# A change to a kernel

A Trainium2 kernel in raw Bass. Each change is traced through the code before it is run; then its result is given, and at the end why.

## The inputs

From the reference program:

~~~python
kernel_name = 'mk_gnn_preln_d4_gnn_r16_819a9d'
~~~

The reference program's inputs, by name, type and shape:

~~~text
x: float32 [6250, 96]
src: int32 [100000]
dst: int32 [100000]
edge_attr_32: float32 [100000, 32]
edge_type_8: int32 [100000]
L0_gnn_We: float32 [32, 96]
L0_gnn_be: float32 [96]
L0_gnn_W1: float32 [96, 96]
L0_gnn_b1: float32 [96]
L0_gnn_W2: float32 [96, 96]
L0_gnn_b2: float32 [96]
L0_gnn_gamma: float32 [96]
L0_gnn_beta: float32 [96]
L1_gnn_t_emb: float32 [1, 384]
L1_gnn_W1: float32 [96, 96]
L1_gnn_b1: float32 [96]
L1_gnn_W2: float32 [96, 96]
L1_gnn_b2: float32 [96]
L1_gnn_We: float32 [384, 96]
L1_gnn_be: float32 [96]
L2_gnn_weights: float32 [2, 8, 8, 12, 12]
L2_gnn_loop_w: float32 [2, 96, 96]
L2_gnn_bias: float32 [2, 96]
~~~

## The kernel

This version passes the check below. Parts that the changes do not touch are left out, as marked.

~~~python
import concourse.bass as bass
# ... lines 2 to 8 stand in the diff
N, D, E = 6250, 96, 100000
NB = -(-N // P)
LAST = N - (NB - 1) * P
W = NB * D
ED = 32
RELS, BASES = 8, 8
SUB = D // BASES
T_DIM = 384
STEPS = 10
# ... lines 18 to 21 left out
ECP = EC + 1
CH = 71
NCH = EC // CH
assert NCH * CH == EC and NCH % 2 == 1
# ... lines 26 to 28 left out
assert MCH * MC == EC and MCH % RING_S == RING_S - 1
GT = 8
SLOTS = 4
T = 832
assert T >= E // P + NB and T % (GT * SLOTS) == 0
ROUNDS = T // (GT * SLOTS)
PADT = GT
GROUPS = T // GT
RW = 4 + D
RS = D + 1
SW = 2
BANK = 512
CB = BANK // D
# ... lines 42 to 50 left out
assert KN * KC == ECP and KN % 2 == 1
# ... lines 52 to 54 left out
assert QN == 17 and QL == 3 * MC + 1 and QC * SG <= 512
assert SG * SB == NB and SG == 7
GC = SB * P
CELLS = NB * SG
PAIRS = 1152
PAIR_RING = 6
LAG = 2
PHASES = ((4, 192), (8, 576), (12, T))
TAKE = PAIRS // 3
assert E // P + NB + (SG - 1) * NB <= PAIRS and sum(r for r, _ in PHASES) + LAG == ROUNDS
assert (ROUNDS - LAG) * SLOTS * 2 * PAIR_RING == PAIRS and CELLS % 2 == 1
assert all(t >= min(T, 2 * PAIR_RING * SLOTS * sum(r for r, _ in PHASES[:i + 1])) for i, (_, t) in enumerate(PHASES))
# ... lines 67 to 71 left out
class Count:
# ... lines 73 to 77 left out
    def enter(self, i, per):
        self.kept.append((self.value, per))
        self.value = self.value + i * per
        self.at = self.value
    def leave(self, trips):
        before, per = self.kept.pop()
        self.value = before + per * trips
def build(nc, x, src, dst, edge_attr_32, edge_type_8, L0_gnn_We, L0_gnn_be, L0_gnn_W1, L0_gnn_b1,
# ... lines 86 to 88 left out
    with ctx:
        ctx.enter_context(nc.allow_non_contiguous_dma("small weights, transposed on the way"))
        def sb(name, shape, dt=F32):
            return ctx.enter_context(nc.sbuf_tensor(name, shape, dt))
        def sem(name):
            return ctx.enter_context(nc.semaphore(name))
        rec_dst = nc.dram_tensor("rec_dst", (P * T, RW), I32).ap()
        rec_src = nc.dram_tensor("rec_src", (P * T, SW), I32).ap()
# ... lines 97 to 101 left out
        counts = nc.dram_tensor("edge_counts", (SG, P, NB * GC), U8).ap()
        counts_T = nc.dram_tensor("edge_counts_T", (SG, P, NB * GC), U8).ap()
        cell_dram = nc.dram_tensor("pairs_at_cell_end", (NB, SG), I32).ap()
        rec_dst_rows = rec_dst.rearrange("(p t) w -> p (t w)", p=P)
        rec_src_rows = rec_src.rearrange("(p t) w -> p (t w)", p=P)
        xs = sb("x_residual", [P, W])
        h = sb("h", [P, W])
        acc = sb("edge_sums", [P, W])
        tab = sb("own_term", [P, W])
        hT_whole = sb("h_transposed", [P, NB * P])
        hT = hT_whole[0:D, :]
        tile_rows = sb("table_rows_of_tiles", [P, 2 * T], I32)
        row_src, row_rel = tile_rows[:, 0:T], tile_rows[:, T:2 * T]
        src_col = sb("source_column", [P, T])
        by_src = tile_rows[:, :].rearrange("p (t w) -> p t w", w=SW)
        loc_dst = sb("place_of_target", [P, T])
        tiles_dst = sb("block_of_tile_dst", [1, T + 2 * PADT], I32)
        record_row = sb("record_row", [P, ECP], I32)
# ... lines 120 to 122 left out
        def halves(a, lo, n):
            return a[:, lo:lo + (n + 1) // 2].bitcast(BF16)[:, 0:n]
        def work(k, dt=F32):
            whole, k = (tab, k) if k < 6 else (hT_whole, k)
            lo = k * ECP if k < 6 else (k - 6) * ECP
            v = whole[:, lo:lo + ECP]
            return v.bitcast(dt) if dt != F32 else v
        assert 6 * ECP <= W and 2 * ECP <= NB * P
        ints = {"src": work(0, I32), "dst": work(1, I32), "type": work(2, I32)}
        blk = {"src": work(3), "dst": work(4)}
        cum, eq, pos_f = work(5), work(6, I32), work(7)
        zero_row = acc[:, 0:ECP]
        blk_d, blk_s, grp = halves(tab, 4301, ECP), halves(tab, ECP, ECP), halves(tab, ECP + 391, ECP)
        of_group = halves(tab, 2 * ECP, ECP * SG).rearrange("p (c g) -> p c g", g=SG)
        assert 2 * ECP + ECP * SG // 2 <= 4301 and 4301 + ECP // 2 <= W and 391 * 2 == ECP
        rows = sb("rows", [P, SLOTS, GT, RS])
        flat = rows[:, :, :, :].rearrange("p s t w -> p (s t w)")
        low, high = flat[:, 0:ECP].bitcast(I32), flat[:, ECP:2 * ECP].bitcast(I32)
        low_t, high_t = hT_whole[:, 0:ECP].bitcast(I32), hT_whole[:, ECP:2 * ECP].bitcast(I32)
        cell_counts = hT_whole[0:NB, 0:SG * ECP].rearrange("p (g c) -> p g c", g=SG)
        ends_hi = halves(acc, 0, SG * ECP)[0:NB, :].rearrange("p (g c) -> p g c", g=SG)
        ends_lo = halves(flat, 0, SG * ECP)[0:NB, :].rearrange("p (g c) -> p g c", g=SG)
        block_T = halves(hT_whole, 0, QC * P)
        same = [halves(hT_whole, QC * P // 2 + i * BANK // 2, BANK) for i in range(3)]
        at_sel = QC * P // 2 + 3 * BANK // 2
        picked = hT_whole[:, at_sel:at_sel + QC * SG].rearrange("p (c g) -> p c g", g=SG)
        place_f = hT_whole[:, at_sel + QC * SG:at_sel + QC * (SG + 1)]
        place_i = hT_whole[:, at_sel + QC * (SG + 1):at_sel + QC * (SG + 2)].bitcast(I32)
        place_h = hT_whole[:, at_sel + QC * (SG + 2):at_sel + QC * (SG + 3)].bitcast(I32)
        assert SG * ECP <= NB * P and at_sel + QC * (SG + 3) <= NB * P
        onehot = sb("onehot", [P, 2, GT * P])
        idx_st = sb("staged_rows", [P, SLOTS, GT], I32)
        rec_in = sb("records_in", [P, SLOTS, GT, RW], I32)
        rec_flat = rec_in[:, :, :, :].rearrange("p s t w -> p (s t w)").bitcast(F32)
        ea_in = rec_flat[:, 0:RING_S * MC * ED].rearrange("p (s w) -> p s w", s=RING_S)
        ZW = RW * T // ZEROS
        zeros = rec_flat[:, RING_S * MC * ED:RING_S * MC * ED + ZW]
        block_rows = halves(rec_flat, RING_S * MC * ED + ZW, SG * P)
        assert ZW * ZEROS == RW * T and ZW >= ECP and RING_S * MC * ED + ZW + SG * P // 2 <= SLOTS * GT * RW
        STAGE = 4736
        stage_flat = sb("staged_records", [P, STAGE])
        stage = stage_flat[:, 0:RING_S * MC * RW].bitcast(I32).rearrange("p (s c w) -> p s c w", s=RING_S, c=MC)
        stage_src = stage_flat[:, 0:2 * CH * SW].bitcast(I32).rearrange("p (s c w) -> p s c w", s=2, c=CH)
        stage_pos_flat = sb("staged_record_rows", [P, 2 * CH], I32)
# ... lines 167 to 170 left out
        def bytes_of(a, lo, n, dt):
            size = 2 if dt == F16 else 1 if dt == F8 else 4
            return a[:, lo // 4:(lo + n * size) // 4].bitcast(dt) if dt != F32 else a[:, lo // 4:lo // 4 + n]
        stage_f = stage_flat
        one_pair = (GC + P) * 2
        code_oh = [bytes_of(stage_f, i * one_pair, GC, F16) for i in range(PAIR_RING)]
        place_oh = [bytes_of(stage_f, i * one_pair + GC * 2, P, F16) for i in range(PAIR_RING)]
        cell_st = [bytes_of(stage_f, PAIR_RING * one_pair + i * GC, GC, F8) for i in range(SG)]
        assert PAIR_RING * one_pair + SG * GC <= STAGE * 4
        idx_all = hT_whole[:, 0:4 * T].bitcast(I32).rearrange("p (t w) -> p t w", w=4)
        at_ge = 4 * T
        cell_ge = halves(hT_whole, at_ge, SG * TAKE)[0:NB, :].rearrange("p (g k) -> p g k", g=SG)
# ... lines 183 to 190 stand in the diff
        turn_in = bytes_of(stage_f, rel_bytes, SG * GC, F8)
        turn_out = bytes_of(stage_f, rel_bytes + SG * GC, SG * GC, F8)
        assert rel_bytes + 2 * SG * GC <= STAGE * 4 and RING_S * MC * RW <= STAGE
        over = sb("over_16", [P, CELLS])
        slot_bytes = SB * GC
        slots = [bytes_of(hT_whole, i * slot_bytes, slot_bytes, F8) for i in range(4)] \
            + [bytes_of(stage_f, i * slot_bytes, slot_bytes, F8) for i in range(3)]
        assert 3 * slot_bytes <= STAGE * 4
        z = tab[:, :].bitcast(F16).rearrange("p (b f) -> p b f", f=2 * D)
# ... lines 200 to 203 left out
        before = sb("before", [P, P])
        upto = sb("upto", [NB, NB])
        places = sb("places", [P, GT * P])
        tile_no = src_col[0:NB, :]
        tile_ge = onehot[0:NB, 0, 0:T]
        of_block = halves(onehot[:, :, :].rearrange("p s w -> p (s w)"), 0, 2 * KC * NB).rearrange(
            "p (s c b) -> p s c b", s=2, c=KC)
        ident16 = sb("ident_16", [P, P], BF16)
        after = sb("after", [P, 4 * P], BF16)
        blk_no = sb("block_numbers", [P, NB], BF16)
        grp_no = sb("group_numbers", [P, SG], BF16)
        part_no = sb("partition_number", [P, 1])
# ... lines 216 to 221 stand in the diff
        cell_pairs = sb("cell_pairs", [NB, SG])
        cell_i = sb("cell_int", [NB, SG], I32)
        cell_lim = sb("cell_limit", [NB, SG])
        pair_w = sb("pair_weights", [NB, 2, P], BF16)
        col_no = sb("column_numbers", [P, GC], F16)
        feat_max = sb("feature_max", [P, 2, D])
        feat_col = sb("feature_scale", [D, 2])
        feat_b = sb("feature_scale_b", [D, P])
# ... lines 230 to 251 left out
        tot_i = sb("tot_i", [P, NB], I32)
# ... lines 253 to 255 left out
        totT_i = sb("totT_i", [NB, 1], I32)
        endT = sb("endT", [NB, 1])
        deg = {"dst": sb("deg_dst", [P, NB]), "src": sb("deg_src", [P, NB])}
# ... lines 259 to 267 left out
        hist_room = onehot[:, :, :].rearrange("p s w -> p (s w)").bitcast(mybir.dt.bfloat16)
        oh_loc = hist_room[:, 0:2 * MC * P].rearrange("p (s c n) -> p s c n", s=2, c=MC)
        oh_blk = hist_room[:, 2 * MC * P:2 * MC * (P + NB)].rearrange("p (s c b) -> p s c b", s=2, c=MC)
        place_no = sb("place_no", [P, P], F16)
# ... lines 272 to 274 left out
        flag = sb("flag", [1, 1], I32)
        f1 = sb("L3_factor", [P, NB])
        f2 = sb("L3_last_factor", [P, NB])
        psum = ctx.enter_context(nc.psum_tensor("bank", [P, 8 * BANK], F32))
        banks = [psum[:, i * BANK:(i + 1) * BANK] for i in range(8)]
        wide = banks[0:4]
        tbank, pbank, part = banks[0:2], banks[2:4], banks[4:8]
        cell_sums = psum[:, :].rearrange("p (b n) -> p b n", n=BANK)
        HALF = GC // 2
        def tile_sum(g, j):
            return wide[2 * (g % 2) + j // 4][:, (j % 4) * D:(j % 4 + 1) * D]
        count_bank, same_bank, place_bank = banks[0:2], banks[0:2], banks[7]
        edge_T, edge_out = banks[6], (banks[4], banks[5], banks[3])
# ... lines 288 to 343 left out
        pair_ready = sem("pair_ready")
        pairs_done = sem("pairs_done")
        cells_free = sem("cells_free")
        cell_kept = sem("cell_kept")
        cell_out = [sem(f"cell_out{i}") for i in range(SG)]
        sums_kept = sem("sums_kept")
# ... lines 350 to 369 left out
        pe_begun = sem("pe_begun")
# ... lines 371 to 375 left out
        rows_free = sem("rows_free")
# ... lines 377 to 414 left out
        def by_node(s, lo=0, hi=NB):
# ... lines 416 to 424 left out
        def values_of(eng, a, lo, n, least, most):
            return nc.values_load_multi_w_load_instructions(
                a[0:1, bass.ds(lo, n)], engines=(eng.engine,), min_val=least, max_val=most,
                skip_runtime_bounds_check_because="the tables are bounded when they are made")[1]
        def limits_of(eng, a, lo, n, least, most):
            return nc.values_load_multi_w_load_instructions(
                a[0:1, bass.ds(lo, n)], engines=(eng.engine,), min_val=least, max_val=most)[1]
        block = ctx.enter_context(nc.Block())
        @block.sync
        def _(sp):
# ... lines 435 to 443 left out
            def load_ea(slot, at, read):
                if read is not None:
                    sp.wait_ge(ea_read, read)
                sp.dma_start(ea_in[:, slot, :], ea_cols[:, bass.ds(at, MC * ED)]).then_inc(ea_arrived[slot], 16)
# ... lines 448 to 466 left out
            for k in range(ZEROS):
                sp.dma_start(rec_dst_rows[:, k * ZW:(k + 1) * ZW], zeros.bitcast(I32)).then_inc(rec_zero, 16)
            for k in range(2):
                sp.dma_start(rec_src_rows[:, k * T:(k + 1) * T], zeros[:, 0:T].bitcast(I32)).then_inc(rec_zero, 16)
# ... lines 471 to 480 left out
            sp.dma_start(table_rows, tab[:, :]).then_inc(table_out, 16)
# ... lines 482 to 485 left out
            def load_records(G, g):
                sp.wait_ge(rec_free, G + 1)
                sp.dma_start(rec_in[:, g, :, :].rearrange("p t w -> p (t w)"),
                             rec_dst_rows[:, bass.ds(G * (GT * RW), GT * RW)]).then_inc(rec_arrived[g], 16)
            for g in range(SLOTS):
                load_records(g, g)
            lo = 0
            for i, (_, hi) in enumerate(PHASES):
                sp.dma_start(idx_all[:, lo:hi, :], rec_tiles[:, lo:hi, 0:4]).then_inc(idx_all_in[i], 16)
                lo = hi
# ... lines 496 to 498 left out
            def stage_rows(first, source):
                with sp.Fori(0, ROUNDS) as it:
                    for g in range(SLOTS):
                        sp.wait_ge(rows_free, ((first + it) * SLOTS + g + 1) * GT)
                        sp.dma_start(idx_st[:, g, :], source(it * (SLOTS * GT) + g * GT)).then_inc(idx_in[g], 16)
# ... lines 504 to 514 left out
            with sp.If(over_most == 0):
                def load_slots(n, source):
                    for c in range(SG):
# ... lines 518 to 522 left out
                        sp.dma_start(slots[c].bitcast(U8), source(c)).then_inc(counts_in[c], 16)
# ... lines 524 to 536 left out
            with sp.Else():
                for k in range(2):
                    sp.wait_ge(table_ready, 2 + k)
                    sp.dma_start(table_rows, tab[:, :]).then_inc(table_out, 16)
# ... lines 541 to 552 left out
                with sp.Fori(0, STEPS) as k:
                    sp.wait_ge(table_ready, k + 4)
                    sp.dma_start(table_rows, tab[:, :]).then_inc(table_out, 16)
# ... lines 556 to 561 left out
        def _(pool):
# ... lines 563 to 594 left out
            at = bass.IndirectOffsetOnAxis
# ... lines 596 to 610 left out
            def gather(g, source, index, width=D):
                for j in range(GT):
                    pool.indirect_dma_start(out=rows[:, g, j, 0:D], out_offset=None, in_=source,
                                            in_offset=at(ap=index(g, j), axis=0)).then_inc(gathered[g], 16)
            pool.wait_ge(table_out, 16)
            with pool.Fori(0, ROUNDS) as it:
                for g in range(SLOTS):
                    pool.wait_ge(rec_arrived[g], 16 * (it + 1))
                    pool.wait_ge(rows_free, (it * SLOTS + g + 1) * GT)
                    begin()
                    gather(g, table, lambda g, j: rec_in[:, g, j, 0:1])
            def gather_all(source, first):
                with pool.Fori(0, ROUNDS) as it:
                    for g in range(SLOTS):
                        pool.wait_ge(idx_in[g], (first - ROUNDS + it + 1) * 16)
# ... lines 626 to 662 left out
        def _(act):
# ... lines 664 to 684 left out
            def keep_same(at, columns):
                for j in range(-(-columns // 4)):
                    w = min(4, columns - 4 * j) * P
                    act.wait_ge(same_ps, at + j + 1)
# ... lines 689 to 702 left out
            def put_together(slot, at_col):
                nc.scalar.copy(stage[:, slot, :, 0:1], srow[:, bass.ds(at_col, MC)].unsqueeze(2))
                nc.scalar.copy(stage[:, slot, :, 1:2], rrow[:, bass.ds(at_col, MC)].unsqueeze(2))
                nc.scalar.copy(stage[:, slot, :, 2:3].bitcast(F32), dloc[:, bass.ds(at_col, MC)].unsqueeze(2))
                nc.scalar.copy(stage[:, slot, :, 3:4].bitcast(F32), sloc[:, bass.ds(at_col, MC)].unsqueeze(2))
                nc.scalar.copy(stage_pos[:, slot, :], record_row[:, bass.ds(at_col, MC)]).then_inc(staged, 1)
# ... lines 709 to 759 left out
            def keep_cells(row, parity):
                ends = limits_of(act, cell_ends, row * SG, SG, 1, PAIRS + PAIR_RING)
                for g in range(SG):
                    q = row * SG + g
                    at = 2 * ((parity + g) % 2)
                    cell = cell_sums[:, at:at + 2, 0:HALF]
                    act.wait_ge(pairs_done, ends[g])
                    act.wait_ge(cell_out[g], row * 16 + 16)
                    act.sem_inc(act_begun, 1)
                    nc.scalar.copy(cell_st[g].rearrange("p (b n) -> p b n", n=HALF), cell,
                                   saturate=False).then_inc(cell_kept, 1)
                    nc.scalar.activation(cell, cell, ACT.Relu, bias=minus[:, 0:1],
                                         accum_out=over[:, bass.ds(q, 1)]).then_inc(cells_free, 1)
                    act.wait_ge(cell_kept, q + 1)
                    act.dma_start(counts_T[g, :, bass.ds(row * GC, GC)], cell_st[g].bitcast(U8)).then_inc(cell_out[g], 16)
            with act.Fori(0, NB // 2) as i:
# ... lines 776 to 782 stand in the diff
            nc.scalar.copy(loc_dst[:, :], idx_all[:, :, 2].bitcast(F32)).then_inc(unpacked, 1)
            act.wait_ge(unpacked, 3)
            def keep_transposed(n):
                for q in range(NT):
                    act.wait_ge(hT_ps, n * NT + q + 1)
                    w = min(4, NB - 4 * q) * P
                    nc.scalar.copy(hT[:, q * BANK:q * BANK + w], tbank[q % 2][0:D, 0:w]).then_inc(hT_sb, 1)
            keep_transposed(0)
            for q in range(NT):
                w = min(4, NB - 4 * q) * P
                at_q = slice(q * BANK, q * BANK + w)
# ... lines 794 to 800 left out
            for q in range(NT):
                w = min(4, NB - 4 * q) * P
                at_q = slice(q * BANK, q * BANK + w)
# ... lines 804 to 810 left out
            def transform(l):
                keep_transposed(3 + l)
                for b in range(NB):
# ... lines 814 to 817 left out
                    lo = (tbank if r % 2 else pbank)[0]
                    nc.scalar.copy(rel_st[:, r % 2, 0:4 * D], lo[:, 0:4 * D]).then_inc(rel_a, 1)
            def silu():
                act.wait_ge(silu_in, 1)
                nc.scalar.activation(acc[:, :], tab[:, :], ACT.Sigmoid).then_inc(silu_out, 1)
            act.wait_ge(flag_ready, 1)
            over_most = act.value_load(flag[0:1, 0:1], min_val=0, max_val=1)
            with act.If(over_most == 0):
                def keep_dense(n):
                    act.wait_ge(sums_used, n + 1)
                    for j in range(SB):
                        act.wait_ge(bank_done, n * SB + SB + j + 1)
                        nc.scalar.copy(sums[:, j, :], banks[j][:, 0:2 * D]).then_inc(bank_free, 1)
                def load_turn(row):
                    act.dma_start(turn_in.rearrange("p (g n) -> p g n", g=SG).bitcast(U8),
                                  counts_T[:, :, bass.ds(row * GC, GC)].rearrange("g p n -> p g n")).then_inc(turn_in_done, 16)
                def keep_turned(row, more=True):
# ... lines 835 to 837 left out
                    for q in range(TURNS):
# ... lines 839 to 841 left out
                        nc.scalar.copy(turn_out[:, 4 * q * P:4 * q * P + m], banks[4 + q % 3][:, 0:m],
# ... lines 843 to 846 left out
                    act.dma_start(counts[:, :, bass.ds(row * GC, GC)].rearrange("g p n -> p g n"),
                                  turn_out.rearrange("p (g n) -> p g n", g=SG).bitcast(U8)).then_inc(turn_out_done, 16)
# ... lines 849 to 870 left out
            with act.Else():
# ... lines 872 to 878 left out
                def put_src(slot, at_col, waits):
# ... lines 880 to 883 left out
                    nc.scalar.copy(stage_pos_src[:, slot, :], record_row[:, bass.ds(at_col, CH)]).then_inc(s_staged, 1)
# ... lines 885 to 897 left out
        def _(pe):
            pe.sem_inc(rows_free, SLOTS * GT)
# ... lines 900 to 916 left out
            def sort_sums(k):
# ... lines 918 to 924 left out
                for half in range(2):
                    last = nc.tensor.matmul(part[half][0:1, 0:T // 2], ones[0:NB, 0:1],
                                            tile_ge[:, half * (T // 2):(half + 1) * (T // 2)], start=True, stop=True)
# ... lines 928 to 945 left out
            def find_places(number, columns):
                groups = -(-columns // 4)
                pe.wait_ge(block_T_ready, number + 1)
                def compare(j):
# ... lines 950 to 953 left out
                    nc.tensor.matmul(bank[:, 0:w * P], ident16[:, :], after[:, 0:w * P], start=True, stop=False,
                                     skip_group_check=True)
                    for k in range(w):
                        a = block_T[0:NB, (4 * j + k) * P:(4 * j + k + 1) * P]
                        last = nc.tensor.matmul(bank[:, k * P:(k + 1) * P], a, a, start=False, stop=True,
                                                skip_group_check=True)
# ... lines 960 to 985 left out
            for half in range(2):
                last = nc.tensor.matmul(part[half][0:1, 0:T // 2], ones[0:NB, 0:1],
                                        tile_ge[:, half * (T // 2):(half + 1) * (T // 2)], start=True, stop=True)
# ... lines 989 to 1013 left out
            pe.wait_ge(ends_ready, SG + 1)
            nc.tensor.matmul(tbank[1][0:NB, 0:1], upto[:, :], totT[:, :], start=True, stop=True).then_inc(endT_ready, 1)
            for i in range(3):
                pe.wait_ge(cell_ge_ready, i + 1)
                for k in range(3):
                    for g in range(SG):
                        a = cell_over_b[:, g, :] if k == 2 else pair_w[:, 1 if k == 1 and g == SG - 1 else 0, :]
                        last = nc.tensor.matmul(banks[k][:, 0:TAKE], a, cell_ge[:, g, :], start=(g == 0),
# ... lines 1022 to 1059 stand in the diff
            at_round = 0
            for rounds, _ in PHASES:
                with pe.Fori(0, rounds) as it:
                    for g in range(SLOTS):
                        message_sums(g, (it + (LAG + at_round)) * SLOTS + g)
                        pair_sums((it + at_round) * (SLOTS * 2 * PAIR_RING) + g * (2 * PAIR_RING))
                at_round += rounds
            def transpose_nodes(n, a):
                pe.wait_ge(hT_in, n + 1)
# ... lines 1069 to 1078 left out
            for q in range(NT):
                w = min(4, NB - 4 * q) * P
                at_q = slice(q * BANK, q * BANK + w)
# ... lines 1082 to 1108 left out
            def sum_slot(g, G):
                pe.wait_ge(onehot_ready, G + 1)
                pe.wait_ge(tile_added, G - GROUPS + 1)
                for j in range(GT):
                    nc.tensor.matmul(tile_sum(g, j), onehot[:, g % 2, j * P:(j + 1) * P], rows[:, g, j, 0:D],
                                     start=True, stop=True).then_inc(rows_free, 1)
# ... lines 1115 to 1120 left out
            def sum_edges(first):
                with pe.Fori(0, ROUNDS) as it:
                    sum_round(first + it)
            def transform(l):
# ... lines 1125 to 1127 left out
                for b in range(NB):
# ... lines 1129 to 1133 left out
                    for half in range(2):
                        last = nc.tensor.matmul(pair[half][:, 0:4 * D], hT[:, b * P:(b + 1) * P],
                                                rw[l][:, half * 4 * D:(half + 1) * 4 * D], start=True, stop=True)
# ... lines 1137 to 1141 left out
            with pe.If(over_most == 0):
                def dense(n, z0, cell):
                    for c in range(SG):
                        pe.wait_ge(z_ready, z0 + c + 1)
                        pe.wait_ge(counts_in[c], (n + 1) * 16)
                        for j in range(SB):
                            if c == 0:
                                pe.wait_ge(bank_free, n * SB + j + 1)
                            if c == 0 or j == 0:
                                pe.sem_inc(pe_begun, 1)
                            for i in range(SB):
                                at = cell(i, j)
                                last = nc.tensor.matmul(banks[j][:, 0:2 * D], slots[c][:, at:at + P],
# ... lines 1155 to 1160 left out
                def turn(row, g):
# ... lines 1162 to 1164 left out
                    for q in range(3 * g, min(TURNS, 3 * g + (3 if g < SLOTS - 1 else 4))):
                        if q >= 3:
                            pe.wait_ge(turn_kept, row * TURNS + q - 1)
                        pe.sem_inc(pe_begun, 1)
                        for b in range(4 * q, min(NB, 4 * q + 4)):
                            last = nc.tensor.matmul(banks[4 + q % 3][:, (b - 4 * q) * P:(b - 4 * q + 1) * P],
                                                    turn_in[:, b * P:(b + 1) * P], ident16[:, :], start=True, stop=True)
                        last.then_inc(turned, 1)
                    if g == SLOTS - 1:
                        pe.wait_ge(turn_kept, row * TURNS + TURNS + 1)
                        pe.sem_inc(pe_begun, 1)
                        for b in range(NB):
                            last = nc.tensor.matmul(banks[7][:, b:b + 1], turn_out[:, b * P:(b + 1) * P], ones_8[:, :],
                                                    start=False, stop=True, skip_group_check=True)
# ... lines 1179 to 1183 left out
                for k in range(2):
                    with pe.Fori(0, SG) as g:
                        dense(k * SG + g, k * SG, lambda i, j: j * GC + i * P)
                    transpose_nodes(1 + k, acc)
# ... lines 1188 to 1191 left out
                    if not k:
# ... lines 1193 to 1196 left out
                        nc.tensor.matmul(banks[7][:, 0:D], feat_b[:, :], ident[0:D, 0:D], start=True,
# ... lines 1198 to 1209 left out
            with pe.Else():
                for k in range(2):
                    transpose_nodes(1 + k, acc if k else h)
# ... lines 1213 to 1221 left out
                def count(slot, n, columns):
                    pe.wait_ge(hist_ready, n + 1)
                    for c in range(columns):
                        last = nc.tensor.matmul(pbank[0][:, 0:NB], oh_loc[:, slot, c, :], oh_blk[:, slot, c, :],
                                                start=False, stop=True, skip_group_check=True)
# ... lines 1227 to 1235 left out
        def _(dve):
            chain = Count(dve_step)
            def then(ins):
                chain.step(ins)
                dve.wait_ge(chain.sem, chain.value)
            V = nc.vector
            V.memset(ints["dst"][:, EC:ECP], 2 * NB * P)
            V.memset(ints["src"][:, EC:ECP], 2 * NB * P)
            V.memset(ints["type"][:, EC:ECP], 0).then_inc(edges_set, 1)
            V.memset(zeros, 0.0).then_inc(zeros_made, 1)
            V.memset(xs[:, (NB - 1) * D:W], 0.0)
            V.memset(we_diag[:, :], 0.0)
# ... lines 1248 to 1253 stand in the diff
            V.memset(rw[0][:, :], 0.0)
            V.memset(rw[1][:, :], 0.0)
            V.memset(stage_flat[:, 0:2 * RELS * D], 0.0).then_inc(memset_done, 1)
            def norm(number, relu_to):
                for b in range(NB):
                    V.bn_stats(stats[:, b, :], xs[:, b * D:(b + 1) * D]).then_inc(dve_step, 1)
                chain.value = chain.value + NB
                dve.wait_ge(dve_step, chain.value)
# ... lines 1262 to 1271 left out
            def places_and_blocks(key, loc, row):
                then(V.memset(blk[key][:, EC:ECP], 2.0 * NB))
                then(V.memset(loc[:, EC:ECP], 0.0))
                for lo, hi, n in ((0, EC, P), (EC, ECP, ER)):
                    a = ints[key][0:n, lo:hi]
                    then(V.tensor_scalar(low[0:n, lo:hi], a, P - 1, None, ALU.bitwise_and))
                    then(V.tensor_scalar(high[0:n, lo:hi], a, 7, None, ALU.logical_shift_right))
                    then(V.tensor_copy(blk[key][0:n, lo:hi], high[0:n, lo:hi]))
                    then(V.tensor_scalar(loc[0:n, lo:hi], low[0:n, lo:hi], 1.0, None, ALU.add))
                    if row is not None:
                        then(V.scalar_tensor_tensor(row[0:n, lo:hi], low[0:n, lo:hi], float(NB), high[0:n, lo:hi],
# ... lines 1283 to 1286 left out
            then(V.tensor_scalar(high_t, ints["dst"], 7, None, ALU.logical_shift_right))
            then(V.tensor_copy(blk_d, high_t))
            dve.sem_inc(blocks_ready, 1)
            then(V.tensor_scalar(low_t, ints["dst"], P - 1, None, ALU.bitwise_and))
            then(V.tensor_scalar(dloc[:, :], low_t, 1.0, None, ALU.add))
            then(V.tensor_scalar(high_t, ints["src"], 7, None, ALU.logical_shift_right))
            then(V.tensor_scalar(low_t, ints["src"], P - 1, None, ALU.bitwise_and))
            then(V.tensor_scalar(sloc[:, :], low_t, 1.0, None, ALU.add))
            then(V.scalar_tensor_tensor(srow[:, :], low_t, float(NB), high_t, ALU.mult, ALU.add))
            then(V.scalar_tensor_tensor(rrow[:, :], srow[:, :], float(RELS), ints["type"], ALU.mult, ALU.add))
            then(V.tensor_scalar(high_t, high_t, 37.0, None, ALU.mult))
            then(V.tensor_scalar(high_t, high_t, 8, None, ALU.logical_shift_right))
            then(V.tensor_copy(grp, high_t))
            then(V.tensor_tensor(of_group, grp_no[:, :].unsqueeze(1).broadcast_to([P, ECP, SG]),
                                 grp.unsqueeze(2).broadcast_to([P, ECP, SG]), ALU.is_equal))
            for i in range(KN):
                if i >= 2:
                    dve.wait_ge(of_block_used, i - 1)
                V.tensor_tensor(of_block[:, i % 2, :, :], blk_no[:, :].unsqueeze(1).broadcast_to([P, KC, NB]),
                                blk_d[:, i * KC:(i + 1) * KC].unsqueeze(2).broadcast_to([P, KC, NB]),
                                ALU.is_equal).then_inc(of_block_ready, 1)
# ... lines 1308 to 1310 left out
            then(V.tensor_scalar(totT_i[:, :], totT[:, :], float(P - 1), None, ALU.add))
            then(V.tensor_scalar(totT_i[:, :], totT_i[:, :], 7, None, ALU.logical_shift_right))
# ... lines 1313 to 1319 left out
            then(V.tensor_scalar(totT[:, :], totT[:, :], float(P), None, ALU.mult))
# ... lines 1321 to 1329 left out
            def block_columns(number, columns):
                dve.wait_ge(block_row_in, 16 * (number + 1))
                V.tensor_scalar(block_T[0:NB, 0:columns * P], block_T[0:NB, 0:columns * P], part_no[0:NB, 0:1], None,
                                ALU.is_equal).then_inc(block_T_ready, 1)
            def record_rows(number, columns, c0):
# ... lines 1335 to 1340 left out
                then(V.tensor_scalar(place_h[:, 0:n], place_i[:, 0:n], 7, None, ALU.logical_shift_right))
                then(V.tensor_scalar(place_i[:, 0:n], place_i[:, 0:n], P - 1, None, ALU.bitwise_and))
                V.scalar_tensor_tensor(record_row[:, c0:c0 + n], place_i[:, 0:n], float(T), place_h[:, 0:n], ALU.mult,
# ... lines 1344 to 1349 left out
            def block_of_tiles(number):
                dve.wait_ge(off_ready, number)
                then(V.memset(tiles_dst[:, :].bitcast(F32), 0.0))
                then(V.tensor_scalar(tiles_dst[:, :], tiles_dst[:, :], float(NB), None, ALU.add))
                for half in range(2):
                    lo = PADT + half * (T // 2)
                    then(V.tensor_scalar(tiles_dst[0:1, lo:lo + T // 2], part[half][0:1, 0:T // 2], float(NB - 1), None, ALU.min))
                dve.sem_inc(tiles_known, 1)
            def sort(key):
                for b in range(NB):
                    then(V.tensor_scalar(cum, blk[key], float(b), 0.0, ALU.is_equal, ALU.add,
# ... lines 1361 to 1363 left out
                then(V.tensor_scalar(totT_i[:, :], tbank[0][0:NB, 0:1], float(P - 1), None, ALU.add))
                then(V.tensor_scalar(totT_i[:, :], totT_i[:, :], 7, None, ALU.logical_shift_right))
                then(V.tensor_scalar(totT[:, :], totT_i[:, :], 1.0, None, ALU.max))
                dve.sem_inc(tilesT_ready, 1)
                then(V.tensor_scalar(tot_i[:, :], pbank[0][:, 0:NB], float(P - 1), None, ALU.add))
                then(V.tensor_scalar(tot_i[:, :], tot_i[:, :], 7, None, ALU.logical_shift_right))
                then(V.tensor_scalar(tot[:, :], tot_i[:, :], 1.0, None, ALU.max))
                then(V.tensor_tensor_scan(ends[:, :], tot[:, :], acc[:, 0:NB], 0.0, ALU.add, ALU.add))
                then(V.tensor_tensor(start[:, :], ends[:, :], tot[:, :], ALU.subtract))
                then(V.scalar_tensor_tensor(start[:, :], start[:, :], float(P), pbank[1][:, 0:NB], ALU.mult, ALU.add))
# ... lines 1374 to 1379 left out
                for b in range(NB):
                    then(V.tensor_scalar(eq, blk[key], float(b), None, ALU.is_equal))
# ... lines 1382 to 1384 left out
                then(V.tensor_scalar(high, low, 7, None, ALU.logical_shift_right))
                then(V.tensor_scalar(low, low, P - 1, None, ALU.bitwise_and))
                V.scalar_tensor_tensor(record_row[:, :], low, float(T), high, ALU.mult, ALU.add).then_inc(pos_ready, 1)
# ... lines 1388 to 1402 left out
            V.memset(rows[:, :, :, D:RS], 1.0).then_inc(sums_zero, 1)
            V.tensor_tensor(blocks(tab), blocks(h), by_feature(be_row[:, :], NB), ALU.add).then_inc(table_ready, 1)
            dve.wait_ge(last_staged, 1)
            then(V.tensor_copy(cell_i[:, :], cell_end[:, :]))
            then(V.tensor_scalar(cell_i[:, :], cell_i[:, :], 7, None, ALU.logical_shift_right))
# ... lines 1408 to 1413 left out
            then(V.tensor_scalar(cell_i[:, :], cell_i[:, :], 7, None, ALU.logical_shift_right))
# ... lines 1415 to 1418 left out
            then(V.tensor_tensor(cell_over[:, 0:SG - 1], cell_over[:, 0:SG - 1], cell_first[:, 1:SG], ALU.subtract))
            then(V.tensor_tensor(cell_over[:, SG - 1:SG], cell_over[:, SG - 1:SG], endT[:, :], ALU.subtract))
            then(V.tensor_tensor_scan(cell_pairs[:, :], cell_n[:, :], cell_zero[:, :], 0.0, ALU.add, ALU.add))
            then(V.tensor_copy(totT[:, :], cell_pairs[:, SG - 1:SG]))
            dve.sem_inc(ends_ready, 1)
            then(V.tensor_copy(cell_over_b, cell_over[:, :].unsqueeze(2).broadcast_to([NB, SG, P])))
            dve.wait_ge(endT_ready, 2)
            then(V.tensor_tensor(totT[:, :], tbank[1][0:NB, 0:1], totT[:, :], ALU.subtract))
# ... lines 1427 to 1435 stand in the diff
                V.tensor_tensor(cell_ge, tile_no[:, 0:TAKE].unsqueeze(1).broadcast_to([NB, SG, TAKE]),
# ... lines 1437 to 1444 stand in the diff
            then(V.tensor_copy(place_no[:, :], places[:, 0:P]))
            then(V.memset(psum[:, 0:6 * BANK], 0.0))
            dve.sem_inc(pairs_known, 1)
            def make_onehot(g, G, places_of):
                dve.wait_ge(rows_free, (G + SLOTS - 1) * GT)
                V.tensor_tensor(onehot[:, g % 2, :].rearrange("p (t n) -> p t n", t=GT),
                                places[:, :].rearrange("p (t n) -> p t n", t=GT),
                                places_of.unsqueeze(2).broadcast_to([P, GT, P]), ALU.is_equal).then_inc(onehot_ready, 1)
            def add_messages(it, g):
                dve.wait_ge(rec_arrived[g], it * 16 + 16)
                make_onehot(g, it * SLOTS + g, rec_in[:, g, :, 2].bitcast(F32))
                dve.wait_ge(gathered[g], it * (16 * GT) + 16 * GT)
                m = rows[:, g, :, 0:D]
                V.tensor_tensor(m, m, rec_in[:, g, :, 4:RW].bitcast(F32), ALU.add).then_inc(pre_ready, 1)
                dve.wait_ge(pre_ready, it * SLOTS + g + 1)
                V.tensor_scalar(m, m, 0.0, None, ALU.max).then_inc(msg_ready, 1)
# ... lines 1461 to 1485 stand in the diff
                dve.wait_ge(idx_all_in[n], 16)
                word = [idx_all[:, lo:hi, w] for w in range(4)]
                then(V.scalar_tensor_tensor(src_col[:, lo:hi], word[0], float(P), word[2].bitcast(F32), ALU.mult, ALU.add))
                then(V.scalar_tensor_tensor(src_col[:, lo:hi], word[3].bitcast(F32), -float(P * NB), src_col[:, lo:hi],
# ... lines 1490 to 1504 stand in the diff
                    make_onehot(g, (it + first) * SLOTS + g, places_of(it * (SLOTS * GT) + g * GT))
                def add_slot(it, g):
                    A = (it + (first - ROUNDS)) * SLOTS + g
                    of = values_of(dve, tiles_dst, it * (SLOTS * GT) + (g * GT + PADT), GT, 0, NB - 1)
                    dve.wait_ge(rows_free, (it + first) * (SLOTS * GT) + (g + 1 + SLOTS) * GT)
                    for j in range(GT):
                        dve.wait_ge(sum_added, A * GT + (j + 1))
                        a = acc[:, bass.ds(of[j] * D, D)]
# ... lines 1513 to 1527 left out
            V.tensor_tensor(h[:, :], h[:, :], acc[:, :], ALU.add).then_inc(hT_in, 1)
# ... lines 1529 to 1534 left out
            for q in range(NT):
                w = min(P * 4, N - q * BANK)
                dve.wait_ge(mlp_out, q + 1)
                V.bn_stats(bstats[:, q, :], hT[:, q * BANK:q * BANK + w]).then_inc(dve_step, 1)
# ... lines 1539 to 1553 left out
            then(V.tensor_scalar(dinv, deg["dst"][:, :], 1.0, None, ALU.add))
            then(V.tensor_scalar(norm2[:, :], deg["dst"][:, :], 1.0, None, ALU.max))
# ... lines 1556 to 1578 left out
            def silu():
                dve.sem_inc(silu_in, 1)
                dve.wait_ge(silu_out, 1)
                then(V.tensor_tensor(tab[:, :], tab[:, :], acc[:, :], ALU.mult))
                then(V.tensor_tensor(tab[:, :], tab[:, :], h[:, :], ALU.add))
                then(V.tensor_tensor(xs[:, :], xs[:, :], tab[:, :], ALU.add))
            def relation_layer(l, first):
                dve.sem_inc(hT_in, 1)
                projected(2 + l, tab, None, bias2[:, l, :])
# ... lines 1588 to 1594 left out
                sum_edges(first, lambda t: loc_dst[:, bass.ds(t, GT)])
                then(V.tensor_tensor(blocks(acc), blocks(acc), by_node(norm2), ALU.mult))
                then(V.tensor_tensor(acc[:, :], acc[:, :], tab[:, :], ALU.add))
                if l == 0:
                    then(V.tensor_scalar(h[:, :], acc[:, :], 0.0, None, ALU.max))
                else:
                    then(V.tensor_tensor(xs[:, :], xs[:, :], acc[:, :], ALU.add))
# ... lines 1602 to 1608 left out
            with dve.If(over_most == 0):
# ... lines 1610 to 1704 left out
                V.tensor_tensor(xs[:, :], xs[:, :], acc[:, :], ALU.add).then_inc(y_ready, 1)
            with dve.Else():
# ... lines 1707 to 1730 left out
                def histogram(slot, c0, n, used):
# ... lines 1732 to 1736 left out
                    V.tensor_tensor(oh_blk[:, slot, 0:n, :], bc,
                                    blk["src"][:, bass.ds(c0, n)].unsqueeze(2).broadcast_to([P, n, NB]),
                                    ALU.is_equal).then_inc(hist_ready, 1)
# ... lines 1740 to 1761 left out
                V.tensor_tensor(xs[:, :], xs[:, :], acc[:, :], ALU.add).then_inc(y_ready, 1)
# ... lines 1763 to 1780 left out
~~~

## The check

Each version is built for the chip and then run in the instruction-level simulator with its race detector on. The run must end, and the outputs must be finite and agree with the reference within bounds. A version can fail by a data race, a semaphore race, a deadlock, NaN or inf, wrong values, a read of memory that it has not written, or a refusal by the build. The simulator fills memory that was never written with NaN and refuses most reads of bytes that still belong to an earlier tile. The race detector takes semaphore waits and drains, with what follows from them, as order. Queue order serves between TensorE's matmuls and transposes, except in the row-tile case below; on another engine it does not order a compute instruction's write after an earlier compute instruction's read, whatever the distance. It also counts as data races, when nothing orders them, two engines on one PSUM bank and 32-partition quadrant, reads included; two matmuls from different row tiles of one tiling mode into one bank and quadrant; and two Pool instructions in which different Q7 cores both read or both write the same 16 partitions, the cores being counted from each operand's start partition. A wait on an engine's compute instruction covers its earlier compute instructions. Most reads of SBUF or PSUM bytes last written under another tensor's name are refused, padding included.

## Change 1, to the kernel above

~~~diff
--- before.py
+++ after.py
@@ -2,7 +2,8 @@
 from concourse import mybir
 from contextlib import ExitStack
 F32, I32 = mybir.dt.float32, mybir.dt.int32
-F16, BF16, F8, U8 = mybir.dt.float16, mybir.dt.bfloat16, mybir.dt.float8e4, mybir.dt.uint8
+F16, BF16, F8 = mybir.dt.float16, mybir.dt.bfloat16, mybir.dt.float8e4
+U8, U16 = mybir.dt.uint8, mybir.dt.uint16
 ALU, ACT = mybir.AluOpType, mybir.ActivationFunctionType
 X = mybir.AxisListType.X
 P = 128
@@ -183,8 +184,10 @@
         cell_over_b = halves(hT_whole, at_ge + SG * TAKE // 2, SG * P)[0:NB, :].rearrange("p (g n) -> p g n", g=SG)
         assert at_ge + SG * TAKE // 2 + SG * P // 2 <= NB * P
         group_base = tile_rows[:, 0:PAIRS].bitcast(F32)
-        pair_t, pair_q, pair_at = (tab[0:1, i * PAIRS:(i + 1) * PAIRS].bitcast(I32) for i in range(3))
-        assert 3 * PAIRS <= W and PAIRS <= 2 * T
+        pair_t, pair_at = (tab[0:1, i * PAIRS:(i + 1) * PAIRS].bitcast(I32) for i in range(2))
+        pair_q = tab[0:1, 2 * PAIRS:2 * PAIRS + PAIRS // 2].bitcast(U16)
+        tile_at = tab[0:1, 3 * PAIRS:3 * PAIRS + T].bitcast(I32)
+        assert 3 * PAIRS + T <= W and PAIRS <= 2 * T
         cell_ends = record_row[0:1, 0:CELLS]
         tile_bank = loc_dst[0:1, 0:T].bitcast(I32)
         rel_bytes = 2 * RELS * D * 4
@@ -216,6 +219,7 @@
         cell_tot = sb("cell_total", [NB, SG])
         cell_end = sb("cell_end", [NB, SG])
         cell_zero = sb("cell_zero", [NB, SG])
+        no_sum = sb("no_sum", [P, RS])
         cell_first = sb("cell_first_tile", [NB, SG])
         cell_n = sb("cell_tiles", [NB, SG])
         cell_over = sb("cell_shares_tile", [NB, SG])
@@ -776,7 +780,7 @@
                 for odd in range(2):
                     keep_cells(2 * i + odd, odd)
             keep_cells(NB - 1, 0)
-            act.wait_ge(sums_kept, NB + 2)
+            act.wait_ge(sums_kept, NB)
             act.wait_ge(pairs_done, PAIRS + PAIR_RING)
             nc.scalar.copy(row_src[:, :], idx_all[:, :, 0]).then_inc(unpacked, 1)
             nc.scalar.copy(row_rel[:, :], idx_all[:, :, 1]).then_inc(unpacked, 1)
@@ -1022,38 +1026,34 @@
                                                 stop=(g == SG - 1))
                 last.then_inc(pairs_ps, 1)
             pe.sem_inc(pairs_done, PAIR_RING)
-            pe.sem_inc(sums_kept, 2)
             pe.sem_inc(cells_free, 2)
             pe.sem_inc(tile_added, 2)
             pe.wait_ge(pairs_known, 1)
             def message_sums(g, G):
-                of = limits_of(pe, tiles_dst, G * GT + (PADT - 1), GT + 1, 0, NB)
-                at = values_of(pe, tile_bank, G * GT, GT, 4 * BANK, 5 * BANK)
+                at = values_of(pe, tile_bank, G * GT, 1, 4 * BANK, 6 * BANK)[0]
                 pe.wait_ge(onehot_ready, G + 1)
                 pe.wait_ge(msg_ready, G + 1)
                 for j in range(GT):
-                    def product(first):
-                        nc.tensor.matmul(psum[:, bass.ds(at[j], RS)], onehot[:, g % 2, j * P:(j + 1) * P], rows[:, g, j, :],
-                                         start=first, stop=True, skip_group_check=True).then_inc(rows_free, 1)
-                    with pe.If(of[j + 1] != of[j]):
-                        pe.wait_ge(sums_kept, of[j + 1] + 1)
-                        product(True)
-                    with pe.Else():
-                        product(False)
+                    nc.tensor.matmul(psum[:, bass.ds(at, RS)], onehot[:, g % 2, j * P:(j + 1) * P], rows[:, g, j, :],
+                                     start=False, stop=True, skip_group_check=True).then_inc(rows_free, 1)
+                    if j + 1 < GT:
+                        at = values_of(pe, tile_bank, G * GT + (j + 1), 1, 4 * BANK, 6 * BANK)[0]
+            def pair_target(k):
+                return (values_of(pe, pair_q, k, 1, 1, CELLS + 1)[0], values_of(pe, pair_at, k, 1, 0, 2 * BANK)[0])
             def pair_sums(k0):
-                for half in range(2):
-                    lo = k0 + half * PAIR_RING
-                    q = limits_of(pe, pair_q, lo, PAIR_RING, 1, CELLS + 1)
-                    at = values_of(pe, pair_at, lo, PAIR_RING, 0, 2 * BANK)
-                    for i in range(PAIR_RING):
-                        pe.wait_ge(pair_ready, lo + i + 1)
-                        pe.wait_ge(cells_free, q[i])
-                        pe.sem_inc(pe_begun, 1)
-                        for j in range(2):
-                            last = nc.tensor.matmul(psum[:, bass.ds(at[i] + j * BANK, HALF)], place_oh[i],
-                                                    code_oh[i][:, j * HALF:(j + 1) * HALF], start=False, stop=True,
-                                                    skip_group_check=True)
-                        last.then_inc(pairs_done, 1)
+                q, at = pair_target(k0)
+                for k in range(2 * PAIR_RING):
+                    i = k % PAIR_RING
+                    pe.wait_ge(pair_ready, k0 + k + 1)
+                    pe.wait_ge(cells_free, q)
+                    pe.sem_inc(pe_begun, 1)
+                    for j in range(2):
+                        last = nc.tensor.matmul(psum[:, bass.ds(at + j * BANK, HALF)], place_oh[i],
+                                                code_oh[i][:, j * HALF:(j + 1) * HALF], start=False, stop=True,
+                                                skip_group_check=True)
+                    last.then_inc(pairs_done, 1)
+                    if k + 1 < 2 * PAIR_RING:
+                        q, at = pair_target(k0 + (k + 1))
             with pe.Fori(0, LAG) as it:
                 for g in range(SLOTS):
                     message_sums(g, it * SLOTS + g)
@@ -1248,6 +1248,7 @@
             V.memset(minus[:, :], -float(MOST))
             V.memset(minus_one[:, :], -1.0)
             V.memset(cell_zero[:, :], 0.0)
+            V.memset(no_sum[:, :], 0.0)
             V.memset(pair_w[:, 0, :], 1.0)
             V.memset(pair_w[:, 1, :], -float(SG - 1))
             V.memset(ones_8[:, :], 1.0)
@@ -1427,9 +1428,12 @@
             then(V.tensor_scalar(cell_pairs[:, :], cell_pairs[:, :], totT[:, 0:1], None, ALU.add))
             then(V.tensor_scalar(cell_i[:, :], cell_pairs[:, :], float(PAIR_RING), None, ALU.add))
             dve.sem_inc(ends_known, 1)
-            then(V.tensor_scalar(tile_bank, tiles_dst[0:1, PADT:PADT + T], 1, None, ALU.bitwise_and))
-            then(V.tensor_scalar(tile_bank, tile_bank, float(BANK), float(4 * BANK), ALU.mult, ALU.add))
             dve.wait_ge(table_out, 16)
+            then(V.tensor_scalar(tile_bank, tiles_dst[0:1, PADT:PADT + T], 3, None, ALU.bitwise_and))
+            then(V.tensor_scalar(tile_at, tiles_dst[0:1, PADT:PADT + T], 2, None, ALU.logical_shift_right))
+            then(V.tensor_scalar(tile_at, tile_at, 1, None, ALU.bitwise_and))
+            then(V.tensor_scalar(tile_at, tile_at, float(BANK), float(4 * BANK), ALU.mult, ALU.add))
+            then(V.scalar_tensor_tensor(tile_bank, tile_bank, float(RS), tile_at, ALU.mult, ALU.add))
             for i in range(3):
                 of = slice(i * TAKE, (i + 1) * TAKE)
                 then(V.tensor_scalar(cell_lim[:, :], cell_pairs[:, :], -float(i * TAKE), None, ALU.add))
@@ -1437,8 +1441,9 @@
                                 cell_lim[:, :].unsqueeze(2).broadcast_to([NB, SG, TAKE]), ALU.is_ge).then_inc(cell_ge_ready, 1)
                 dve.wait_ge(pairs_ps, i + 1)
                 then(V.tensor_scalar(group_base[:, of], banks[1][:, 0:TAKE], float(GC), -float(P * NB - 1), ALU.mult, ALU.add))
-                then(V.tensor_scalar(pair_q[:, of], banks[0][0:1, 0:TAKE], 1.0, None, ALU.add))
-                then(V.tensor_scalar(pair_at[:, of], pair_q[:, of], 1, None, ALU.bitwise_and))
+                then(V.tensor_scalar(pair_at[:, of], banks[0][0:1, 0:TAKE], 1.0, None, ALU.add))
+                then(V.tensor_copy(pair_q[:, of], pair_at[:, of]))
+                then(V.tensor_scalar(pair_at[:, of], pair_at[:, of], 1, None, ALU.bitwise_and))
                 then(V.tensor_scalar(pair_at[:, of], pair_at[:, of], -float(2 * BANK), float(2 * BANK), ALU.mult, ALU.add))
                 then(V.tensor_tensor(pair_t[:, of], tile_no[0:1, 0:TAKE], banks[2][0:1, 0:TAKE], ALU.subtract))
                 then(V.tensor_scalar(pair_t[:, of], pair_t[:, of], float(i * TAKE), float(T - 1), ALU.add, ALU.min))
@@ -1461,25 +1466,31 @@
             def keep_sums(G):
                 of, after = blocks_of(dve, tiles_dst, G * GT)
                 of = of + after
-                at = values_of(dve, tile_bank, G * GT, GT, 4 * BANK, 5 * BANK)
+                dve.wait_ge(rows_free, G * GT + (GT + SLOTS * GT))
                 for j in range(GT):
                     with dve.If(of[j + 1] != of[j + 2]):
-                        dve.wait_ge(rows_free, G * GT + (j + SLOTS * GT + 1))
-                        V.tensor_copy(deg["dst"][:, bass.ds(of[j + 1], 1)], psum[:, bass.ds(at[j] + D, 1)])
-                        V.tensor_copy(acc[:, bass.ds(of[j + 1] * D, D)], psum[:, bass.ds(at[j], D)]).then_inc(sums_kept, 1)
+                        at = values_of(dve, tile_bank, G * GT + j, 1, 4 * BANK, 6 * BANK)[0]
+                        V.tensor_copy(deg["dst"][:, bass.ds(of[j + 1], 1)], psum[:, bass.ds(at + D, 1)])
+                        V.tensor_copy(acc[:, bass.ds(of[j + 1] * D, D)], psum[:, bass.ds(at, D)])
+                        V.tensor_copy(psum[:, bass.ds(at, RS)], no_sum[:, :]).then_inc(sums_kept, 1)
+            def pair_onehots(lo):
+                t = values_of(dve, pair_t, lo, 1, 0, T - 1)[0]
+                for k in range(2 * PAIR_RING):
+                    i = k % PAIR_RING
+                    dve.wait_ge(pairs_done, lo + k + 1)
+                    V.tensor_scalar(code_oh[i], col_no[:, :], group_base[:, bass.ds(lo + k, 1)], src_col[:, bass.ds(t, 1)],
+                                    ALU.add, ALU.is_equal)
+                    V.tensor_scalar(place_oh[i], place_no[:, :], idx_all[:, bass.ds(t, 1), 3].bitcast(F32), None,
+                                    ALU.is_equal).then_inc(pair_ready, 1)
+                    if k + 1 < 2 * PAIR_RING:
+                        t = values_of(dve, pair_t, lo + (k + 1), 1, 0, T - 1)[0]
+            def records_read(G):
                 dve.wait_ge(onehot_ready, G + 1)
                 dve.sem_inc(rec_free, 1)
-            def pair_onehots(lo):
-                t = values_of(dve, pair_t, lo, PAIR_RING, 0, T - 1)
-                for i in range(PAIR_RING):
-                    dve.wait_ge(pairs_done, lo + i + 1)
-                    V.tensor_scalar(code_oh[i], col_no[:, :], group_base[:, bass.ds(lo + i, 1)], src_col[:, bass.ds(t[i], 1)],
-                                    ALU.add, ALU.is_equal)
-                    V.tensor_scalar(place_oh[i], place_no[:, :], idx_all[:, bass.ds(t[i], 1), 3].bitcast(F32), None,
-                                    ALU.is_equal).then_inc(pair_ready, 1)
             with dve.Fori(0, LAG) as it:
                 for g in range(SLOTS):
                     add_messages(it, g)
+                    records_read(it * SLOTS + g)
                     keep_sums(it * SLOTS + g)
             at_round, lo = 0, 0
             for n, (rounds, hi) in enumerate(PHASES):
@@ -1490,15 +1501,15 @@
                                             ALU.mult, ALU.add))
                 with dve.Fori(0, rounds) as it:
                     for g in range(SLOTS):
-                        at = (it + at_round) * (SLOTS * 2 * PAIR_RING) + g * (2 * PAIR_RING)
+                        G = (it + (LAG + at_round)) * SLOTS + g
                         add_messages(it + (LAG + at_round), g)
-                        pair_onehots(at)
-                        keep_sums((it + (LAG + at_round)) * SLOTS + g)
-                        pair_onehots(at + PAIR_RING)
+                        pair_onehots((it + at_round) * (SLOTS * 2 * PAIR_RING) + g * (2 * PAIR_RING))
+                        records_read(G)
+                        keep_sums(G)
                 at_round, lo = at_round + rounds, hi
             dve.wait_ge(pairs_done, PAIRS + PAIR_RING)
             dve.wait_ge(cells_free, CELLS + 2)
-            dve.wait_ge(sums_kept, NB + 2)
+            dve.wait_ge(sums_kept, NB)
             def sum_edges(first, places_of):
                 then(V.memset(acc[:, :], 0.0))
                 def slot_onehot(it, g):
~~~

### Trace

1. Hunks in order.
- Imports: adds `U16`.
- Tables: `pair_q` becomes a U16 view of `tab`; `tile_at` takes `tab` columns 3456 to 4288.
- New SBUF tensor `no_sum` [P, RS].
- ACT waits `sums_kept` for NB instead of NB + 2.
- PE: `sums_kept` loses its initial 2; `message_sums` drops its If/Else and always uses `start=False`, with addresses in banks 4 and 5; `pair_sums` loads one target at a time.
- DVE memset of `no_sum`.
- `table_out` wait moved up; `tile_bank` recomputed.
- `pair_q` made by a copy out of `pair_at`.
- `keep_sums` waits once, copies out, then zeroes PSUM; `pair_onehots` covers 12 pairs; `records_read` is split off.
- Phase loop reordered; the last DVE wait is for NB.

2. Sizes. N = 6250 gives NB = 49, so W = 49 * 96 = 4704. `3 * PAIRS + T` = 3456 + 832 = 4288, which fits. `pair_q` occupies 2304 to 2880 and `tile_at` starts at 3456, so they are disjoint from `pair_t` and `pair_at` (0 to 2304). `no_sum` adds 97 * 4 = 388 bytes per partition; the SBUF total cannot be formed from the printed lines.

3. Is `tab` still being read when `tile_at` is written? `dve.wait_ge(table_out, 16)` now stands before the first `tile_at` write, so the table DMA has landed. `tile_bank` lies in `loc_dst`, as before. Each step goes through `then`, so its read-after-write hazards have waits.

4. Addresses. For block 0: bits 0, 0, so 2048. Block 3: 3 * 97 + 2048 = 2339. Block 4: `(4 >> 2) & 1` = 1, so 2560. Block 7: 2560 + 291 = 2851, ending at 2948, below 3072. Block 48: 48 & 3 = 0, (48 >> 2) & 1 = 0, so 2048. Each slot of 97 columns stays within one bank (291 + 97 = 388 of 512). The bound `6 * BANK` covers them. The tiles are clamped by `float(NB - 1), None, ALU.min`, so none names block 49.

5. Can two blocks share a slot while both are open? Slots repeat every 8 blocks. One group holds GT = 8 tiles, and block numbers rise by at most one per tile because `totT` is at least 1. Eight tiles therefore name at most eight successive blocks, all in distinct slots. Block b + 8 can begin only in a later group than the one where b ends. The slot of b must be zero by then.

6. Does PE start group G + 1 while DVE reads bank 4 or 5? `message_sums` for G + 1 waits `pe.wait_ge(msg_ready, G + 1)` with its own G, that is, value G + 2 here. That increment belongs to `add_messages` of the next group, issued on DVE after `keep_sums(G)`. By the check, a wait on an engine's compute instruction covers its earlier compute instructions, so all evacuation copies and the zeroing are ordered before. In the other direction, `dve.wait_ge(rows_free, G * GT + (GT + SLOTS * GT))` is, for G = 0, 40 = 32 initial + 8 products; for G = 1, 48; for the last, 103, 864 = 32 + 832. All products of group G are done. No PE against DVE conflict arises on these banks, so losing the `sums_kept` wait on PE is covered.

7. Other PSUM traffic during `keep_sums`. `pair_at` is 0 or 1024 and j adds 512, so pair sums use banks 0 to 3. HALF = 448 fits a bank. ACT's `keep_cells` also uses only banks 0 to 3. No shared bank with 4 or 5.

8. Does accumulation with `start=False` give right numbers? `V.memset(psum[:, 0:6 * BANK], 0.0)` precedes `pairs_known`, on which PE waits. The Trainium skill's PSUM page says a matmul without `first_mm` adds where the bit is set and overwrites where clear, and vector writes leave the bits alone; over zero data both give the same sum. After a block is zeroed, the next block in that slot adds to zero. The values come out right if the zeroing follows the reads. The product `no_sum` write is fp32, legal for VectorE into PSUM.

9. Counts. `sums_kept` rises once per block end: blocks 0 to 48 give 49 = NB, the last one ending against the pad value NB. Both waits match. No initial increment from another engine remains.

10. Deadlock? In a phase step DVE runs `add_messages`, then 12 pair onehots, then `records_read`, then `keep_sums`. PE runs the message sums, then 12 pairs. First step: k = 0 needs `pairs_done` 1, and 6 were given; k = 6 needs 7, met by PE after pair 0. PE's pair k needs `pair_ready` k + 1, already issued. Then `keep_sums` waits for products that PE completed before its pairs. The cycle never closes. The `rec_free` release is after the onehot and the `pre_ready` wait, so both DVE reads of `rec_in` are done.

11. `pair_q` as U16: values run from 1 to CELLS + 1 = 344, exact in 16 bits. The copy from `pair_at` is waited for before `pair_at` is masked. Whether the register load accepts a 2-byte table cannot be seen in the printed lines, and the Trainium skill does not say.

12. `no_sum` is memset early on DVE and many `then` waits follow, so its read is ordered.

13. The three copies inside the `If`:
`V.tensor_copy(deg["dst"][...], psum[:, bass.ds(at + D, 1)])`
`V.tensor_copy(acc[...], psum[:, bass.ds(at, D)])`
`V.tensor_copy(psum[:, bass.ds(at, RS)], no_sum[:, :]).then_inc(sums_kept, 1)`
For block 0, the second reads columns 2048 to 2143, the first reads 2144, and the third writes 2048 to 2144. What orders that write after those reads? Neither read has an increment, no `then` wraps them, and no wait or drain stands between. The only wait, on `rows_free`, is earlier and concerns PE. By the check, queue order on an engine other than TensorE does not order a compute instruction's write after an earlier compute instruction's read. So an unordered read and write of the same bytes occurs on VectorE, at every block end.

14. Counter-evidence: `keep_cells` on ACT copies `cell` out and then runs an in-place `Relu` on `cell` with its `cell_kept` wait only afterwards. That second instruction also reads the cell itself, which the new zeroing does not. It leaves some doubt about how the detector records this form, yet the stated rule does not exempt the new lines.

15. Weighing. The bank scheme, counts and PE order hold. The fault met first, on every schedule, should be the zeroing write against the two unwaited reads in `keep_sums`, at the first block end. A smaller risk is the 2-byte register load at build. The forecast is a data race.

Verdict before the run: it fails with a data race (chance of passing: 33 in 100).

### Result

The version failed with a data race.

~~~text
RaceCondition: Single-core race (core 0)
WRITE(bank) without proper synchronization with prior op READ(bank) which is DVE instruction #588, but this WRITE is only synchronized with DVE instructions through #575.
Prior Instruction I-26996 : DVE TensorCopy out=[dt.float32@deg_dst_set:R[DVE_tmp_27005][[49, 128], [1, 1]]] in=[dt.float32@bank_set:R[DVE_tmp_27001][[4096, 128], [1, 1]]] 
Current Instruction I-27018 : DVE TensorCopy out=[dt.float32@bank_set:R[DVE_tmp_27010][[4096, 128], [1, 97]]] in=[dt.float32@no_sum_set:[[97, 128], [1, 97]]]  update:S[sums_kept]++1
~~~

## Trying a fix

Step 13 found it: READ DVE #588 is the `deg["dst"]` copy, one column of `bank`; the WRITE is the `no_sum` copy over 97 columns, synchronized only through #575. `acc` has the same slip. One increment on the `acc` copy and a wait cover both reads.

~~~diff
--- before.py
+++ after.py
@@ -781,5 +781,5 @@
                     keep_cells(2 * i + odd, odd)
             keep_cells(NB - 1, 0)
-            act.wait_ge(sums_kept, NB)
+            act.wait_ge(sums_kept, 2 * NB)
             act.wait_ge(pairs_done, PAIRS + PAIR_RING)
             nc.scalar.copy(row_src[:, :], idx_all[:, :, 0]).then_inc(unpacked, 1)
@@ -1472,5 +1472,6 @@
                         at = values_of(dve, tile_bank, G * GT + j, 1, 4 * BANK, 6 * BANK)[0]
                         V.tensor_copy(deg["dst"][:, bass.ds(of[j + 1], 1)], psum[:, bass.ds(at + D, 1)])
-                        V.tensor_copy(acc[:, bass.ds(of[j + 1] * D, D)], psum[:, bass.ds(at, D)])
+                        V.tensor_copy(acc[:, bass.ds(of[j + 1] * D, D)], psum[:, bass.ds(at, D)]).then_inc(sums_kept, 1)
+                        dve.wait_ge(sums_kept, of[j + 1] * 2 + 1)
                         V.tensor_copy(psum[:, bass.ds(at, RS)], no_sum[:, :]).then_inc(sums_kept, 1)
             def pair_onehots(lo):
@@ -1510,5 +1511,5 @@
             dve.wait_ge(pairs_done, PAIRS + PAIR_RING)
             dve.wait_ge(cells_free, CELLS + 2)
-            dve.wait_ge(sums_kept, NB)
+            dve.wait_ge(sums_kept, 2 * NB)
             def sum_edges(first, places_of):
                 then(V.memset(acc[:, :], 0.0))
~~~

Block b starts with 2b increments, its second read brings 2b + 1, and the zeroing copy, issued after the wait, brings 2b + 2. Blocks 0 to 48 end at 98 = 2 * NB, which ACT and DVE now await. The new wait depends only on earlier DVE instructions, so it closes no cycle. It uses a little more register room. The 2-byte loads already ran in the build; later faults in the reordered phases remain the main risk. Chance of passing: 83 in 100.

The patched version ran through, but was refused by a rule of the check.

~~~text
loaded_wait: it waits on a semaphore against a value that is loaded from memory and that nothing bounds; a chip waits for ever on a negative one: load it with value_load(min_val=, max_val=), which asserts them, or wait against max(value, 0): ['DVE_tmp_24044', 'DVE_tmp_24085', 'DVE_tmp_24126', 'DVE_tmp_24167', 'DVE_tmp_24208', 'DVE_tmp_24249', 'DVE_tmp_24290', 'DVE_tmp_24327', 'DVE_tmp_24427', 'DVE_tmp_24468', 'DVE_tmp_24509', 'DVE_tmp_245
~~~

### A second try, on top of the first

The run shows no race any more: the version ran through, so the first cause holds, but its patch fell short of the check's rule on loaded waits. `of[j + 1] * 2 + 1` is a wait value computed from block numbers that `blocks_of` takes out of `tiles_dst`, likely without an asserted range; the named `DVE_tmp` registers are likely those of these waits. A repair can keep a wait between the `acc` copy and the `no_sum` copy, with a value that comes from loop indices alone. Letting every tile add two supplies it: a block end adds one at the `acc` copy and one at the zeroing, and any other tile adds two in an `Else`. Tile `G * GT + j` then finds twice its number, and T tiles end at 2 * T.

~~~diff
--- before.py
+++ after.py
@@ -781,5 +781,5 @@
                     keep_cells(2 * i + odd, odd)
             keep_cells(NB - 1, 0)
-            act.wait_ge(sums_kept, 2 * NB)
+            act.wait_ge(sums_kept, 2 * T)
             act.wait_ge(pairs_done, PAIRS + PAIR_RING)
             nc.scalar.copy(row_src[:, :], idx_all[:, :, 0]).then_inc(unpacked, 1)
@@ -1473,6 +1473,8 @@
                         V.tensor_copy(deg["dst"][:, bass.ds(of[j + 1], 1)], psum[:, bass.ds(at + D, 1)])
                         V.tensor_copy(acc[:, bass.ds(of[j + 1] * D, D)], psum[:, bass.ds(at, D)]).then_inc(sums_kept, 1)
-                        dve.wait_ge(sums_kept, of[j + 1] * 2 + 1)
+                        dve.wait_ge(sums_kept, G * (2 * GT) + (2 * j + 1))
                         V.tensor_copy(psum[:, bass.ds(at, RS)], no_sum[:, :]).then_inc(sums_kept, 1)
+                    with dve.Else():
+                        dve.sem_inc(sums_kept, 2)
             def pair_onehots(lo):
                 t = values_of(dve, pair_t, lo, 1, 0, T - 1)[0]
@@ -1511,5 +1513,5 @@
             dve.wait_ge(pairs_done, PAIRS + PAIR_RING)
             dve.wait_ge(cells_free, CELLS + 2)
-            dve.wait_ge(sums_kept, 2 * NB)
+            dve.wait_ge(sums_kept, 2 * T)
             def sum_edges(first, places_of):
                 then(V.memset(acc[:, :], 0.0))
~~~

Before tile t the semaphore has been given 2t, so the wait for 2t + 1 is met only when every earlier increment and the read's own have landed. The last tile meets the pad value NB, so the final increment, to 1664 = 2 * T, sits on a zeroing copy. No wait takes a loaded value from these lines now. New risks are the count over unrolled branches and the added `Else` blocks, both small. Chance of passing: 88 in 100.

The patched version passed the check.

The run confirms both repairs in the simulator (the patched version was not run on a chip): the race is cured, and the count by tile meets the rule on loaded waits. That `blocks_of` yields unbounded numbers stays a guess at left-out lines. Each block end now waits for its copies before clearing, and every other tile pays an `Else` increment.

## Why change 1 failed

The rule that decides the race is the check's: outside TensorE, queue order does not order a compute instruction's write after an earlier compute instruction's read. Before the change nothing cleared these banks after the copies: PE restarted each sum with `product(True)`, behind `pe.wait_ge(sums_kept, of[j + 1] + 1)`.

The second fault came with the first try. A wait against a value that is loaded from memory and that nothing bounds needs asserted bounds or `max(value, 0)`, because a chip waits for ever on a negative one. The old PE wait took its value through `limits_of`, which passes bounds without skipping the runtime check.

The wait now in place is a real ordering. Whether a chip would be harmed without it is not shown by any run: the stale values that the Trainium skill's Vector engine page reports come from a read after a write, and the fault here is a write after a read.

The trace in hindsight. Step 13 decided it: it names the zeroing and the two reads without increments. These recounts hold: 40, 48 and 864 for `rows_free`, 49 for `sums_kept` as the change left it (1664 in the patched version), 344 for the largest `pair_q`, columns 2048 to 2144 for block 0.

Step 11's doubt is settled: the program was built and simulated, and the patched version keeps the U16 table. Step 14's doubt is settled for this DVE pair only; why `keep_cells` on ACT passes is not shown by any run. Step 2's SBUF total rested on left-out lines, and the build accepted it.

To carry over. When a change makes an engine other than TensorE write a region it has just read, such as VectorE clearing PSUM after copying it out, check that a drain, or a wait that covers the last read, stands before the write. If that wait takes a value loaded from memory, the value must be bounded. An increment on the write itself does not order it after the reads.
